# A change to a kernel

A Trainium2 kernel in raw Bass. Each change is traced through the code before it is run; then its result is given, and at the end why.

## The inputs

From the reference program:

~~~python
kernel_name = 'mk_gnn_ffn_d2_gnn_r8_7b97f5'
~~~

The reference program's inputs, by name, type and shape:

~~~text
x: float32 [1250, 512]
src: int32 [41250]
dst: int32 [41250]
edge_type_32: int32 [41250]
edge_weight1: float32 [41250, 1]
L0_gnn_bases: float32 [8, 512, 512]
L0_gnn_w_comp: float32 [32, 8]
L0_gnn_h_bias: float32 [512]
L0_ffn_w_gating: float32 [512, 16]
L0_ffn_w1: float32 [16, 512, 256]
L0_ffn_w2: float32 [16, 256, 512]
L1_gnn_wc: float32 [512, 512]
L1_gnn_wn: float32 [512, 512]
L1_gnn_bias: float32 [512]
L1_ffn_expert_weights: float32 [512, 2]
L1_ffn_expert_indices: int32 [512, 2]
L1_ffn_w1: float32 [8, 512, 256]
L1_ffn_w2: float32 [8, 256, 512]
~~~

## The kernel

This version passes the check below. Parts that the changes do not touch are left out, as marked.

~~~python
import concourse.bass as bass
from concourse import mybir
from contextlib import ExitStack
P = 128
N = 1250
F = 512
NF = F // P
NT = -(-N // P)
LAST = N - (NT - 1) * P
NP = NT * P
HALF = NT // 2
E = 41250
NREL, NBASE = 32, 8
# ... lines 14 to 16 left out
T1, EX1, TOPK, H1 = 512, 8, 2, 256
TT1 = T1 // P
EPS = 1e-5
BCH = 6
NB = -(-E // (P * BCH))
NCH = NB * BCH
TCOL = NCH + BCH
WIN = 8
W = -(-N // WIN) * WIN + WIN
PITCH = 8
ROWS = 108
RT = NCH // ROWS
THIRD = NCH // 3
CSTEP = 9
GRP = 3
WINN = 16
NGRP = BCH // GRP
PARTS = 3
NPITCH = 4
N_AHEAD = 6
N_PER = 4
EXC = EX0 - 4
# ... lines 39 to 44 stand in the diff
i32 = mybir.dt.int32
ALU = mybir.AluOpType
ACT = mybir.ActivationFunctionType
AX = mybir.AxisListType
ds = bass.ds
assert N_AHEAD + N_PER * EXC == NB and EXC % 2 == 0 and N_PER == 4 and N_AHEAD % 2 == 0
TURN = [0, 4, 8, 14, 3 * NT]
TBANK = [1, 4, 5]
TILE_AT = [6, 12, 17, 23, 28, 34, 39, 45, 50, NB]
SLOTS_ON = 3
SLOTW = P + WIN
SLOT = NF * NBASE * SLOTW
REACH = 2 * P
FAR = 4096.0
STEP, NSTEP, FW = 249, 5, REACH + WIN
def low_tile(n):
    return sum(s <= n for s in TILE_AT)
def begin(t):
    return BCH * TILE_AT[t] + 2 if t < NT - 1 else NCH
def base_at(t, k):
    return begin(t) + k * (begin(t + 1) - begin(t)) // NBASE
BESIDE = {base_at(t_, k_): (t_, k_) for t_ in range(NT - 1) for k_ in range(NBASE)}
# ... lines 67 to 70 left out
def rows(t):
    return P if t < NT - 1 else LAST
def cols(t):
    return min(P, W - t * P)
def build(nc, x, src_cols, dst_cols, wgt_cols, etype, dst_rows, bases, w_comp, h_bias, w_gating, f0_w1, f0_w2,
          wc, wn, g1_bias, x_weights, x_indices, f1_w1, f1_w2, out):
    xs_d = nc.dram_tensor("xs_d", (N, PARTS * F), bf16).ap()
# ... lines 78 to 80 left out
    with ExitStack() as ctx:
# ... lines 82 to 95 left out
        XG = BCH * PARTS * F // 2
        MID = XG + TCOL * PARTS * NBASE // 2
        with nc.sbuf_tensor("mid", [P, MID], f32) as mid:
# ... lines 99 to 102 left out
        def b(at, n):
            return big[:, at:at + n]
        ring = b(0, SLOTS_ON * SLOT + SLOT // 16)
        bases_s = [b(13056 + 2048 * k if k < 4 else 28000 + 2048 * (k - 4), 2048).rearrange("p (k f) -> p k f", k=NF) for k in range(NBASE)]
        def slot(t):
            return b((t % SLOTS_ON) * SLOT, SLOT)
        def slot3(t):
            return slot(t).rearrange("p (q w) -> p q w", w=SLOTW)
# ... lines 111 to 113 left out
        xin = [xin9[:, t] for t in range(NT - 1)] + [b(38368, F)]
        xs = b(13056, PARTS * NT * F // 2).bitcast(bf16).rearrange("p (t s f) -> p t s f", s=PARTS, f=F)
        onet = [b(at, EP // 2).bitcast(bf16) for at in (20736, 22880, 24608)]
        wgt = b(26336, TCOL)
# ... lines 118 to 124 left out
        dst_i = b(10624, TCOL).bitcast(i32)
        iota_i = b(10954, P).bitcast(i32)
        inv = b(22464, NCH)
        gaps = b(38880, NCH)
        lo_n, lo_at, up_at = b(39204, NCH), b(39528, NCH), b(39852, NCH)
        reach = b(27530, NCH)
        top3 = b(39852, NCH // GRP)
        zrow = b(21248, F)
# ... lines 133 to 139 left out
        away, base_v, col_v, col_w, fresh = [b(8704 + NCH * k, NCH) for k in range(5)]
        xg = mid[:, 0:XG].bitcast(bf16).rearrange("p (j s f) -> p j s f", j=BCH, s=PARTS)
        coef = mid[:, XG:XG + TCOL * PARTS * NBASE // 2].bitcast(bf16).rearrange("p (s c b) -> p s c b", s=PARTS, b=NBASE)
        cb = sb("cb", [P, 2, PARTS, BCH, NBASE, WIN], bf16)
        oh = sb("oh", [P, 2, BCH, WIN], bf16)
        rel = sb("rel", [P, TCOL])
        basef = sb("basef", [P, TCOL])
        basei = sb("basei", [1, NB * PITCH], i32)
        src_i = sb("src_i", [P, NCH + 2 * BCH], i32)
        dstf = sb("dstf", [P, TCOL])
# ... lines 150 to 160 left out
        wc4 = sb("wc4", [P, NBASE])
        wpart = sb("wpart", [P, PARTS, NBASE], bf16)
        qmask = sb("qmask", [P, 4])
        wbd = sb("wbd", [P, PARTS, 4, NBASE], bf16)
# ... lines 165 to 191 left out
        nT = big[:, 10240:10240 + UH * W].rearrange("p (u w) -> p u w", w=W)
        adj = big[:, 22880:22880 + NT * NP].rearrange("p (t u) -> p t u", u=NP)
        y2 = big[:, 35680:35680 + 6 * F].rearrange("p (j f) -> p j f", f=F)
        xh3 = big[:, 5120:10240].rearrange("p (t f) -> p t f", f=F)
        xT3 = big[:, 10240:11264].rearrange("p (s k n) -> p s k n", s=2, k=NF)
        beta_s = big[:, 15360:20480].rearrange("p (t f) -> p t f", f=F)
        ulo, uhi, reln = basef, dstf, rel
        base3 = sb("base3", [P, NB * NGRP])
        base3i = basei[:, 0:NB * NPITCH]
        wcs = m(0, 2048).rearrange("p (k f) -> p k f", k=NF)
        wns = m(2048, 2048).rearrange("p (k f) -> p k f", k=NF)
        cnt = sb("cnt", [P, UH])
        rcnt = sb("rcnt", [P, UH])
        w1s = [m(4096 + 2048 * s, 1024) for s in range(2)]
        w2s = [m(5120 + 2048 * s, 1024) for s in range(2)]
        xh4 = big[:, 5120:5120 + TT1 * F].rearrange("p (t f) -> p t f", f=F)
        hT1 = big[:, 12288:12288 + 4 * T1].rearrange("p (s k n) -> p s k n", s=2, k=2)
        ei = sb("ei", [P, TT1, TOPK], i32)
        ew = sb("ew", [P, TT1, TOPK])
        ef = big[:, 11300:11300 + TT1 * TOPK].rearrange("p (t k) -> p t k", k=TOPK)
        comb = big[:, 11400:11400 + TT1 * EX1].rearrange("p (t e) -> p t e", e=EX1)
# ... lines 213 to 219 stand in the diff
        exp_req exp_done mask_ready places slots_ready zrow_ready xe_zero slot_set x1_in
        xe_in0 xe_in1 xe_tp xe_out w1_in0 w1_in1 w2_in0 w2_in1 up relu down y_out y_st0 y_st1 y2_used
        n_zero n_oh n_c n_mm n_acc n_round n_ready tr tr_outa tr_outv xh3_ready alpha alpha_out beta beta_out wc_in wn_in gbias_in tp3 tp3_out
        gm g_out x4_ready tp4 tp4_high tp4_out w_high0 w_high1 w_low0 w_low1 h_high h_low up1 gelu down1 y1_used moe_in out_st dve""".split()
        S = {n: sem(n) for n in names}
        x_in = [sem(f"x_in{k}") for k in range(4)]
        et_in = [sem(f"etype_in{k}") for k in range(3)]
        base_in = [sem(f"base_in{k}") for k in range(NBASE)]
        g = [sem(f"gather{j}") for j in range(BCH)]
        gy = [sem(f"gather_out{j}") for j in range(6)]
        block = ctx.enter_context(nc.Block())
        def window_rounds(eng, k):
            eng.wait_ge(S["rounds_ready"], 1)
            return eng.value_load(rounds_i[0:1, k:k + 1], min_val=k, max_val=W // WIN)
        @block.sync
        def _(sp):
            sp.dma_start(dstr_i[0:ROWS, :, :], dst_rows.rearrange("(t p) e -> p t e", p=ROWS)).then_inc(S["rows_in"], 16)
            for k in range(3):
                sp.dma_start(xin9[:, 3 * k:3 * k + 3, :], x[3 * k * P:(3 * k + 3) * P, :].rearrange("(t p) f -> p t f", p=P)).then_inc(x_in[k], 16)
            sp.dma_start(xin[NT - 1][0:LAST, :], x[(NT - 1) * P:N, :]).then_inc(x_in[3], 16)
# ... lines 240 to 247 stand in the diff
                if n < NBASE:
                    sp.dma_start(bases_s[n], bases[n].rearrange("(k p) f -> p k f", p=P)).then_inc(base_in[n], 16)
                if n == 2:
                    sp.dma_start(hb[:], h_bias.to_broadcast([P, F])).then_inc(S["hb_in"], 16)
                    sp.dma_start(wg[:, :, :], w_gating.rearrange("(k p) e -> p k e", p=P)).then_inc(S["gate_in"], 16)
                    sp.dma_start(x1_d[N:NP, :], zrow[0:NP - N, :]).then_inc(S["xe_zero"], 16)
                if n >= Z_FROM:
                    z = n - Z_FROM
                    sp.dma_start(xe_d[z * ST:(z + 1) * ST, :], zrow[0:ST, :]).then_inc(S["xe_zero"], 16)
                for t in range(NT):
                    if n == min(TILE_AT[t] + 1, NB - 1):
                        if t >= 2:
                            sp.wait_ge(S["xt_used"], t - 1)
                        sp.dma_start(xt[0:rows(t), t % 2, :], x[t * P:t * P + rows(t), :]).then_inc(S[f"xt_in{t % 2}"], 16)
            sp.wait_ge(S["rows_done"], 1)
            for e in range(2):
                sp.dma_start(w1r[e], f0_w1[e].rearrange("(k p) h -> p k h", p=P)).then_inc(S[f"w1_in{e}"], 16)
                sp.dma_start(w2r[e], f0_w2[e].rearrange("(k p) f -> p k f", p=P)).then_inc(S[f"w2_in{e}"], 16)
            sp.wait_ge(S["tile_out0"], 16 * HALF)
            sp.wait_ge(S["tile_out1"], 16 * HALF)
            sp.dma_start(x1[:, 0:NT - 1, :], x1_d[0:(NT - 1) * P, :].rearrange("(t p) f -> p t f", p=P)).then_inc(S["x1_in"], 16)
            sp.dma_start(x1[0:LAST, NT - 1, :], x1_d[(NT - 1) * P:N, :]).then_inc(S["x1_in"], 16)
# ... lines 270 to 290 left out
            for e in range(EX1):
# ... lines 292 to 298 left out
                if e == 1:
                    sp.wait_ge(S["g_out"], NT)
                    sp.dma_start(out[T1:(NT - 1) * P, :].rearrange("(t p) f -> p t f", p=P), x1[:, TT1:NT - 1, :]).then_inc(S["out_st"], 16)
                    sp.dma_start(out[(NT - 1) * P:N, :], x1[0:LAST, NT - 1, :]).then_inc(S["out_st"], 16)
            for t in range(TT1):
                sp.wait_ge(S["y1_used"], TT1 * (EX1 - 1) + t + 1)
                sp.dma_start(out[t * P:(t + 1) * P, :], x1[:, t, :]).then_inc(S["out_st"], 16)
            sp.wait_ge(S["out_st"], 16 * (2 + TT1))
        @block.gpsimd
        def _(pool):
            nc.gpsimd.iota(iota_i[:], pattern=[[1, P]], base=0, channel_multiplier=0).then_inc(S["consts"], 1)
            nc.gpsimd.iota(part_i[:, 0:1], pattern=[[1, 1]], base=0, channel_multiplier=1).then_inc(S["consts"], 1)
            pool.dma_start(src_i[:, 0:NCH], src_cols[:, 0:NCH]).then_inc(S["src_in"], 16)
            pool.dma_start(src_i[:, NCH:NCH + 2 * BCH], src_cols[:, 0:2 * BCH]).then_inc(S["src_in"], 16)
            pool.dma_start(dst_i[:], dst_cols).then_inc(S["edges_in"], 16)
            pool.dma_start(wgt[:], wgt_cols).then_inc(S["edges_in"], 16)
            for k in range(NT):
                ch = slice(BCH * (TILE_AT[k - 1] if k else 0), BCH * TILE_AT[k])
                nc.gpsimd.memset(lo_n[:, ch], float(k * P))
                nc.gpsimd.memset(lo_at[0:1, ch], float((k % SLOTS_ON) * SLOT))
                nc.gpsimd.memset(up_at[0:1, ch], float(((k + 1) % SLOTS_ON - k % SLOTS_ON) * SLOT - P))
                near = ch.start + (BCH if k else 0)
                if k:
# ... lines 322 to 331 stand in the diff
                    pool.wait_ge(S["mm_done"], n * BCH + j + 1)
                    pool.nop(nofuse=True)
                    pool.indirect_dma_start(xg[:, j].rearrange("p s f -> p (s f)"), None, xs_d,
                                            bass.IndirectOffsetOnAxis(idx[:, h, j:j + 1], 0)).then_inc(g[j], 16)
            with pool.Fori(0, NB // 2) as i:
                for h in range(2):
                    gathers(i * 2 + h, h)
            extra = window_rounds(pool, 0)
            with pool.If(extra > 0):
                pool.wait_ge(S["tile_out0"], 16 * HALF)
                pool.wait_ge(S["tile_out1"], 16 * HALF)
                with pool.Fori(0, extra) as r:
                    with pool.Fori(0, NSTEP) as w:
                        with pool.Fori(0, NB // 2) as i:
                            for h in range(2):
                                gathers(r * (NSTEP * NB) + w * NB + i * 2 + h + NB, h)
                        for u in range(2):
                            pool.dma_start(xt[:, u, :], x1_d[ds(w * STEP + u * P, P), :]).then_inc(S["x_rows"], 16)
                        pool.wait_ge(S["x_added"], r * (2 * NSTEP) + w * 2 + 2)
                        pool.nop(nofuse=True)
                        for u in range(2):
                            pool.dma_start(x1_d[ds(w * STEP + u * P, P), :], xo[:, u, :]).then_inc(S["x_stored"], 16)
                        pool.wait_ge(S["x_stored"], r * (32 * NSTEP) + w * 32 + 32)
                for t in range(NT):
                    if t >= 2:
                        pool.wait_ge(S["re_ready"], t - 1)
                    pool.dma_start(xt[0:rows(t), t % 2, :], x1_d[t * P:t * P + rows(t), :]).then_inc(S[f"re_in{t % 2}"], 16)
            pool.end_ifs()
            pool.wait_ge(S["xe_zero"], 16 * (ZPART + 1))
            for k in range(2):
                pool.wait_ge(S["slots_ready"], k + 1)
                for t in range(NT):
                    pool.indirect_dma_start(xe_d, bass.IndirectOffsetOnAxis(slot_i[0:rows(t), k, t:t + 1], 0), xh2[0:rows(t), t, :], None,
                                            bounds_check=SLOTS - 1, oob_is_err=False).then_inc(S["slot_set"], 16)
            def expert_rows(e, h):
                pool.dma_start(xer[:, ds(3 * h, 3), :], xe_d[ds(e * CAP, CAP), :].rearrange("(s p) f -> p s f", p=ST)).then_inc(S[f"xe_in{h}"], 16)
            pool.wait_ge(S["slot_set"], 16 * 2 * NT)
            for e in range(2):
                expert_rows(e, e)
            with pool.Fori(1, EX0 // 2) as i:
                for h in range(2):
                    pool.wait_ge(S["xe_tp"], 6 * i + 3 * h - 3)
                    expert_rows(i * 2 + h, h)
            pool.wait_ge(S["y_st0"], 16 * EX0 // 2)
            pool.wait_ge(S["y_st1"], 16 * EX0 // 2)
            pool.wait_ge(S["up"], EX0)
            for n in range(2 * NT):
                if n >= 6:
                    pool.wait_ge(S["y2_used"], n - 5)
                pool.indirect_dma_start(y2[:, n % 6, :], None, ye_d, bass.IndirectOffsetOnAxis(slot_i[:, 2 + n % 2, n // 2:n // 2 + 1], 0)).then_inc(gy[n % 6], 16)
        @block.scalar
        def _(act):
            roots = [0]
            def root(a, b):
                roots[0] += 1
                act.wait_ge(S["std_req"], roots[0])
# ... lines 388 to 419 stand in the diff
            def coef_middle(k):
                act.wait_ge(S["coef_r"], k + 1)
# ... lines 422 to 431 stand in the diff
            def tile_columns(t):
                act.wait_ge(S["tp"], t + 1)
                if t >= 2:
                    act.wait_ge(S["logits"], t - 1)
                nc.scalar.copy(xT[:, t % 2, :, 0:rows(t)], ps[7][:].rearrange("p (k n) -> p k n", k=NF)[:, :, 0:rows(t)]).then_inc(S["tp_out"], 1)
            def tile_logits(t):
                act.wait_ge(S["logits"], t + 1)
                nc.scalar.copy(lgs[:, t, :], ps[7][:, 0:EX0]).then_inc(S["lg_out"], 1)
            def tile_stored(t):
                root(t, t + 1)
                if t + SLOTS_ON < NT:
                    act.wait_ge(S["folded"], t + 1)
                    nc.scalar.memzero(slot(t)).then_inc(S["slot_zero"], 1)
                act.wait_ge(S["xt_used"], t + 1)
                act.dma_start(x1_d[t * P:t * P + rows(t), :], xo[0:rows(t), t % 2, :]).then_inc(S[f"tile_out{t % 2}"], 16)
            for n in range(NB):
                for t in range(NT - 1):
# ... lines 449 to 454 stand in the diff
                    coef_middle(n // 2)
                for t in range(NT - 2):
                    if n == rows_at(t) // BCH + 1:
                        tile_columns(t)
                        tile_logits(t)
            tile_columns(NT - 2)
            tile_logits(NT - 2)
            tile_stored(NT - 1)
            tile_columns(NT - 1)
            tile_logits(NT - 1)
            extra = window_rounds(act, 0)
            with act.If(extra > 0):
                with act.Fori(0, extra) as r:
                    with act.Fori(0, NSTEP) as w:
                        with act.Fori(0, NB // 2) as i:
                            for h in range(2):
                                next_rows(r * (NSTEP * NB) + w * NB + i * 2 + h + NB, h, i * (2 * BCH) + (h + 2) * BCH)
                for t in range(NT):
                    act.wait_ge(S["re_req"], t + 1)
                    nc.scalar.activation(std[:, t:t + 1], mv[:, t:t + 1, 1], ACT.Sqrt, bias=eps[:]).then_inc(S["re_done"], 1)
                    act.wait_ge(S["re_tp"], t + 1)
                    nc.scalar.copy(xT[:, t % 2, :, 0:rows(t)], ps[7][:].rearrange("p (k n) -> p k n", k=NF)[:, :, 0:rows(t)]).then_inc(S["re_tp_out"], 1)
# ... lines 477 to 482 left out
            nc.scalar.memzero(big[:, 10240:10240 + UH * W]).then_inc(S["n_zero"], 1)
# ... lines 484 to 499 left out
            act.wait_ge(S["tile_out0"], 16 * HALF)
            act.wait_ge(S["tile_out1"], 16 * HALF)
# ... lines 502 to 528 left out
            def own_columns(t):
# ... lines 530 to 532 left out
                nc.scalar.copy(xT3[:, t % 2, :, 0:rows(t)], ps[t % 2][:].rearrange("p (k n) -> p k n", k=NF)[:, :, 0:rows(t)]).then_inc(S["tp3_out"], 1)
            def neighbour_out(t):
                act.wait_ge(S["beta"], t + 1)
                nc.scalar.copy(beta_s[0:rows(t), t, :], ps[6 + t % 2][0:rows(t), :]).then_inc(S["beta_out"], 1)
            for t in range(NT):
                root(t, t + 1)
# ... lines 539 to 556 left out
            root(0, TT1)
# ... lines 558 to 576 left out
        def _(pe):
# ... lines 578 to 585 left out
            pe.wait_ge(S["wbd_ready"], 1)
            def coefficients(k):
                pe.wait_ge(S["onet_ready"], k + 1)
                for u in range(3):
                    n = 3 * k + u
                    if n >= 2:
                        pe.wait_ge(S["coef_out"], n - 1)
                    for j in range(CSTEP):
                        for s in range(PARTS):
                            ins = MM(ps[6 + n % 2][:, j * 32:(j + 1) * 32], onet[k][:, (u * CSTEP + j) * P:(u * CSTEP + j + 1) * P],
                                     wbd[:, s].rearrange("p q b -> p (q b)"), start=s == 0, stop=s == PARTS - 1)
                    ins.then_inc(S["coef_mm"], 1)
            def products(n, h, j, built):
# ... lines 599 to 602 left out
                for f in range(NF):
                    for s in range(PARTS):
                        for c in range(PARTS - s):
                            ins = MM(ps[j][:, f * 64:(f + 1) * 64], xg[:, j, s, f * P:(f + 1) * P],
                                     cb[:, h, c, j].rearrange("p b w -> p (b w)"),
                                     start=s + c == 0, stop=s == PARTS - 1)
                ins.then_inc(S["mm_done"], 1)
            def tile_product(t, base):
                bank = ps[6] if t < NT - 1 else ps[0]
                if base == 0:
# ... lines 613 to 617 left out
                    if t == 0:
                        pe.wait_ge(S["coef_out"], 9)
                if t == 0:
                    pe.wait_ge(base_in[base], 16)
                for k in range(NF):
                    ins = MM(bank[0:rows(t), :], slot3(t)[:, k * NBASE + base, 0:rows(t)], bases_s[base][:, k, :],
# ... lines 624 to 626 left out
            def transpose_tile(t):
# ... lines 628 to 630 left out
                for k in range(NF):
                    ins = nc.tensor.transpose(ps[7][:, k * P:k * P + rows(t)], xh2[0:rows(t), t, k * P:(k + 1) * P], ident[0:rows(t), 0:rows(t)])
# ... lines 633 to 640 left out
            coefficients(0)
            for n in range(NB):
# ... lines 643 to 652 left out
                if n in (0, 2):
                    coefficients(n // 2 + 1)
# ... lines 655 to 663 left out
            with pe.If(extra > 0):
# ... lines 665 to 678 left out
                for t in range(NT):
# ... lines 680 to 682 left out
                    for k in range(NF):
                        ins = nc.tensor.transpose(ps[7][:, k * P:k * P + rows(t)], xh2[0:rows(t), t, k * P:(k + 1) * P], ident[0:rows(t), 0:rows(t)])
# ... lines 685 to 789 left out
            def neighbour_product(t):
# ... lines 791 to 793 left out
                for k in range(NF):
                    ins = MM(ps[6 + t % 2][0:rows(t), :], xT3[:, t % 2, k, 0:rows(t)], wns[:, k, :], start=k == 0, stop=k == NF - 1)
                ins.then_inc(S["beta"], 1)
            def own_product(t):
                if t >= 2:
                    pe.wait_ge(S["alpha_out"], t - 1)
                for k in range(NF):
                    ins = MM(ps[2 + t % 2][0:rows(t), :], xT3[:, t % 2, k, 0:rows(t)], wcs[:, k, :], start=k == 0, stop=k == NF - 1)
                ins.then_inc(S["alpha"], 1)
            for t in range(NT):
# ... lines 804 to 806 left out
                for k in range(NF):
                    ins = nc.tensor.transpose(ps[t % 2][:, k * P:k * P + rows(t)], xh3[0:rows(t), t, k * P:(k + 1) * P], ident[0:rows(t), 0:rows(t)])
# ... lines 809 to 818 left out
            for t in range(NT):
                if t >= 6:
                    pe.wait_ge(S["g_out"], t - 5)
                for u in range(NT):
                    ins = MM(ps[t % 6][0:rows(t), :], adj[0:rows(u), u, t * P:t * P + rows(t)], beta_s[0:rows(u), u, :], start=u == 0, stop=u == NT - 1)
# ... lines 824 to 861 left out
        def _(dve):
            V = nc.vector
            chain = [0]
            def link(ins):
                chain[0] += 1
                ins.then_inc(S["dve"], 1)
                dve.wait_ge(S["dve"], chain[0])
            roots = [0]
            def moments(t, src):
                link(V.bn_stats(stats[0:rows(t), :], src))
                link(V.bn_aggr(mv[0:rows(t), t, :], stats[0:rows(t), :]))
            def inverse_std(a, b):
                roots[0] += 1
                V.engine_nop().then_inc(S["std_req"], 1)
                dve.wait_ge(S["std_done"], roots[0])
                link(V.reciprocal(rstd[:, a:b], std[:, a:b]))
            def normalize(t, dst, src):
                return V.tensor_scalar(dst, src, mv[0:rows(t), t, 0:1], rstd[0:rows(t), t:t + 1], ALU.subtract, ALU.mult)
# ... lines 880 to 883 left out
            dve.wait_ge(S["consts"], 2)
# ... lines 885 to 887 left out
            V.tensor_copy(part[:], part_i[:]).then_inc(S["part_ready"], 1)
            dve.wait_ge(S["part_ready"], 1)
# ... lines 890 to 893 left out
            link(V.tensor_copy(dstr[0:ROWS], dstr_i[0:ROWS]))
            link(V.scalar_tensor_tensor(out=dstm[0:ROWS], in0=dstr[0:ROWS], scalar=float(N), in1=dstr[0:ROWS], op0=ALU.is_lt, op1=ALU.mult))
            link(V.tensor_reduce(mins[:, 0, :], dstr[0:ROWS], AX.X, ALU.min))
            link(V.tensor_reduce(mins[:, 1, :], dstm[0:ROWS], AX.X, ALU.max))
            link(V.tensor_copy(minb[:, :, :], mins[:, 0, :].unsqueeze(2).to_broadcast([ROWS, RT, P])))
            V.tensor_copy(maxb[:, :, :], mins[:, 1, :].unsqueeze(2).to_broadcast([ROWS, RT, P])).then_inc(S["base_mm"], 1)
            def coefficients(k):
                for u in range(3):
                    n = k * 3 + u
                    dve.wait_ge(S["coef_mm"], n + 1)
                    at_ = slice(u * 4 * CSTEP, (u + 1) * 4 * CSTEP)
                    ws = slice(k * THIRD + u * 4 * CSTEP, k * THIRD + (u + 1) * 4 * CSTEP)
                    V.tensor_tensor(coeff[:, at_, :], ps[6 + n % 2][:, 0:CSTEP * 32].rearrange("p (c b) -> p c b", b=NBASE),
                                    wgt[:, ws].unsqueeze(2).to_broadcast([P, 4 * CSTEP, NBASE]), ALU.mult).then_inc(S["coef_out"], 1)
            def coef_rest(k):
                dve.wait_ge(S["coef_h"], k + 1)
                V.tensor_tensor(coeff, coeff, coef[:, 0, k * THIRD:(k + 1) * THIRD], ALU.subtract).then_inc(S["coef_r"], 1)
            def coef_low(k):
                dve.wait_ge(S["coef_m"], k + 1)
                link(V.tensor_tensor(coef[:, 2, k * THIRD:(k + 1) * THIRD], coeff, coef[:, 1, k * THIRD:(k + 1) * THIRD], ALU.subtract))
            def tile_moments(t):
# ... lines 915 to 926 stand in the diff
                dve.wait_ge(S["split_h"], t + 1)
# ... lines 928 to 998 stand in the diff
            def columns(table, at, n, top):
                return nc.values_load_multi_w_load_instructions(
                    table[0:1, ds(at, n)], engines=(mybir.EngineType.DVE,), min_val=0, max_val=top,
                    skip_runtime_bounds_check_because="the table is clamped to the accumulators")[1]
            def build_c(b, h, n):
                V.tensor_tensor(oh[:, h], rel[:, ds(b * BCH, BCH)].unsqueeze(2).to_broadcast([P, BCH, WIN]), io8, ALU.is_equal).then_inc(S["oh_done"], 1)
                dve.wait_ge(S["oh_done"], n + 1)
                for s in range(PARTS):
                    ins = V.tensor_tensor(cb[:, h, s], oh[:, h].unsqueeze(2).to_broadcast([P, BCH, NBASE, WIN]),
                                          coef[:, s, ds(b * BCH, BCH), :].unsqueeze(3).to_broadcast([P, BCH, NBASE, WIN]), ALU.mult)
                ins.then_inc(S["c_ready"], 1)
            def add_window(n, j, a):
                dve.wait_ge(S["mm_done"], n * BCH + j + 1 + BCH)
                dve.wait_ge(S["acc_done"], n * BCH + j + BCH)
                V.tensor_tensor(a, ps[j][:, 0:256].rearrange("p (fb w) -> p fb w", w=WIN), a, ALU.add).then_inc(S["acc_done"], 1)
            def fold(t):
                dve.wait_ge(S["acc_done"], BCH + BCH * TILE_AT[t])
                a = slot3(t + 1)[:, :, 0:WIN]
                V.tensor_tensor(a, slot3(t)[:, :, P:SLOTW], a, ALU.add).then_inc(S["folded"], 1)
                dve.wait_ge(S["folded"], t + 1)
            def tile_rows(t):
                r_ = rows(t)
# ... lines 1021 to 1024 left out
                if t >= 2:
                    dve.wait_ge(S[f"tile_out{t % 2}"], 16 * (t // 2))
                V.tensor_tensor(xo_, (ps[6] if t < NT - 1 else ps[0])[0:r_, :], xt_, ALU.add).then_inc(S["xt_used"], 1)
                dve.wait_ge(S["xt_used"], t + 1)
                moments(t, xo_)
                inverse_std(t, t + 1)
                normalize(t, xh2[0:r_, t, :], xo_).then_inc(S["tile_ready"], 1)
            def rounds_known():
                top = lo_at
                link(V.tensor_tensor(top, gaps, basef[:, 0:NCH], ALU.add))
                link(V.tensor_reduce(base3[:], basef[:, 0:NCH].rearrange("p (g c) -> p g c", c=GRP), AX.X, ALU.min))
                link(V.tensor_reduce(top3[:], top.rearrange("p (g c) -> p g c", c=GRP), AX.X, ALU.max))
                link(V.tensor_tensor(top3[:], top3[:], base3[:], ALU.subtract))
                link(V.tensor_reduce(gap[:, 1:2], top3[:], AX.X, ALU.max))
                link(V.tensor_reduce(gap[:, 0:1], gaps, AX.X, ALU.max))
                link(V.tensor_copy(gap_i[:], gap[:]))
                link(V.tensor_single_scalar(gap_i[:, 0:1], gap_i[:, 0:1], 3, ALU.logical_shift_right))
                link(V.tensor_single_scalar(gap_i[:, 1:2], gap_i[:, 1:2], 4, ALU.logical_shift_right))
                link(V.tensor_copy(gap[:], gap_i[:]))
                link(V.tensor_reduce(top3[:, 0:1], inv, AX.X, ALU.max))
                link(V.scalar_tensor_tensor(out=top3[:, 0:1], in0=gap[:, 0:1], scalar=1.0, in1=top3[:, 0:1], op0=ALU.is_ge, op1=ALU.max))
                link(V.tensor_scalar(gap[:], gap[:], 1.0, None, ALU.add))
# ... lines 1047 to 1062 stand in the diff
                    add_window(n, j, ring[:, ds(col[j], SLOT)].rearrange("p (q w) -> p q w", w=SLOTW)[:, :, 0:WIN])
                    for t in range(NT - 1):
                        if n * BCH + j == rows_at(t):
                            tile_rows(t)
                if n in (2, 4):
                    coef_low(n // 2)
                if n in (0, 2):
# ... lines 1070 to 1075 stand in the diff
            extra = window_rounds(dve, 0)
            with dve.If(extra > 0):
                V.tensor_single_scalar(fresh, inv, 0.0, ALU.is_equal)
                dve.drain()
                with dve.Fori(0, extra) as r:
                    V.tensor_single_scalar(base_v, basef[:, 0:NCH], float(STEP * NSTEP - 1), ALU.min)
                    V.tensor_copy(col_v, basef[:, 0:NCH])
                    with dve.Fori(0, NSTEP) as w:
                        dve.drain()
                        V.tensor_single_scalar(away, base_v, 0.0, ALU.is_lt)
                        V.tensor_tensor(rel[:, 0:NCH], dstf[:, 0:NCH], basef[:, 0:NCH], ALU.subtract)
                        V.memset(b(0, NF * NBASE * FW), 0.0)
                        dve.drain()
                        V.scalar_tensor_tensor(out=away, in0=base_v, scalar=float(STEP), in1=away, op0=ALU.is_ge, op1=ALU.add)
                        dve.drain()
                        V.tensor_tensor(away, away, fresh, ALU.add)
                        dve.drain()
                        V.scalar_tensor_tensor(out=rel[:, 0:NCH], in0=away, scalar=FAR, in1=rel[:, 0:NCH], op0=ALU.mult, op1=ALU.add)
                        V.scalar_tensor_tensor(out=col_w[0:1, :], in0=away[0:1, :], scalar=0.0, in1=col_v[0:1, :], op0=ALU.is_equal, op1=ALU.mult)
                        dve.drain()
                        V.tensor_copy(column_table, col_w[0:1, :].rearrange("o (b j) -> o b j", j=BCH))
                        V.tensor_single_scalar(base_v, base_v, -float(STEP), ALU.add)
# ... lines 1098 to 1100 left out
                        with dve.Fori(0, NB // 2) as i:
                            for h in range(2):
# ... lines 1103 to 1105 left out
                                col = columns(basei, c * PITCH, BCH, REACH)
# ... lines 1107 to 1113 left out
                    V.tensor_single_scalar(basef[:, 0:NCH], basef[:, 0:NCH], float(WIN), ALU.add)
                    V.memset(fresh, 0.0)
                    dve.drain()
                for t in range(NT):
                    r_ = rows(t)
# ... lines 1119 to 1131 left out
            relf = reln[:, 0:NCH].rearrange("p (g c) -> p g c", c=GRP)
            link(V.memset(reln[:, NCH:TCOL], 0.0))
            link(V.tensor_tensor(relf, dstf[:, 0:NCH].rearrange("p (g c) -> p g c", c=GRP), base3[:].unsqueeze(2).to_broadcast([P, NCH // GRP, GRP]), ALU.subtract))
            link(V.tensor_single_scalar(usrc, src_i[:, 0:TCOL], P - 1, ALU.bitwise_and))
            link(V.tensor_single_scalar(hsrc, src_i[:, 0:TCOL], 7, ALU.logical_shift_right))
# ... lines 1137 to 1146 left out
            link(V.tensor_scalar(sm(15), sm(15), float(N), None, ALU.is_lt))
            dve.wait_ge(S["lg_out"], NT)
            V.engine_nop().then_inc(S["rows_done"], 1)
            lg = lgs
            link(V.tensor_reduce(sm(0), lg, AX.X, ALU.max))
            V.tensor_tensor(G(1), lg, bc(sm(0)), ALU.subtract).then_inc(S["exp_req"], 1)
# ... lines 1153 to 1240 left out
            def combine(t):
                r_ = rows(t)
# ... lines 1243 to 1249 left out
                V.engine_nop().then_inc(S["std_req"], 1)
            def norm3(t):
# ... lines 1252 to 1254 left out
                normalize(t, xh3[0:rows(t), t, :], x1[0:rows(t), t, :]).then_inc(S["xh3_ready"], 1)
            def add_alpha(t):
                dve.wait_ge(S["alpha"], t + 1)
                V.tensor_tensor(x1[0:rows(t), t, :], ps[2 + t % 2][0:rows(t), :], x1[0:rows(t), t, :], ALU.add).then_inc(S["alpha_out"], 1)
            for n in range(0, TURN[1], 2):
                adjacency(n)
            link(V.tensor_reduce(cnt[:], nT[:, :, 0:N], AX.X, ALU.add))
# ... lines 1262 to 1276 left out
            for t in range(NT):
                ins = V.tensor_tensor(x1[0:rows(t), t, :], x1[0:rows(t), t, :], gbias[0:rows(t), :], ALU.add)
            link(ins)
            def low(dst, src, high, done):
                V.tensor_tensor(dst, src, high.bitcast(f32), ALU.subtract).then_inc(done, 1)
# ... lines 1282 to 1286 left out
            def graph_out(t):
                r_ = rows(t)
# ... lines 1289 to 1299 left out
            for t in range(TT1):
                dve.wait_ge(S["tp4_high"], t + 1)
                cols_t = slice(t * P, (t + 1) * P)
# ... lines 1303 to 1327 left out
def kernel(**inputs):
# ... lines 1329 to 1336 left out
    arrays = {
        "x": a["x"],
        "src_cols": np.ascontiguousarray(padded(a["src"], TCOL, 0).T),
        "dst_cols": np.ascontiguousarray(padded(a["dst"], TCOL, N).T),
        "wgt_cols": np.ascontiguousarray(padded(a["edge_weight1"], TCOL, 0).T),
        "etype": padded(a["edge_type_32"], NCH, 0).reshape(NCH // 4, 4, P).transpose(1, 0, 2).reshape(4, NCH * P // 4),
        "dst_rows": padded(a["dst"], NCH, N),
# ... lines 1344 to 1352 left out
    out = nc.dram_tensor("out", (N, F), f32, kind="ExternalOutput").ap()
# ... lines 1354 to 1356 left out
~~~

## The check

Each version is built for the chip and then run in the instruction-level simulator with its race detector on. The run must end, and the outputs must be finite and agree with the reference within bounds. A version can fail by a data race, a semaphore race, a deadlock, NaN or inf, wrong values, a read of memory that it has not written, or a refusal by the build. The simulator fills memory that was never written with NaN and refuses most reads of bytes that still belong to an earlier tile. The race detector takes semaphore waits and drains, with what follows from them, as order. Queue order serves between TensorE's matmuls and transposes, except in the row-tile case below; on another engine it does not order a compute instruction's write after an earlier compute instruction's read, whatever the distance. It also counts as data races, when nothing orders them, two engines on one PSUM bank and 32-partition quadrant, reads included; two matmuls from different row tiles of one tiling mode into one bank and quadrant; and two Pool instructions in which different Q7 cores both read or both write the same 16 partitions, the cores being counted from each operand's start partition. A wait on an engine's compute instruction covers its earlier compute instructions. Most reads of SBUF or PSUM bytes last written under another tensor's name are refused, padding included.

## Change 1, to the kernel above

~~~diff
--- before.py
+++ after.py
@@ -39,6 +39,7 @@
 NOSLOT = 8192.0
 X4_AT, H4_AT, W4_AT = 7168, 22880, 35680
 UH = NT
+GROUPS = [0, 3, 6, NT]
 f32 = mybir.dt.float32
 f32r = mybir.dt.float32r
 bf16 = mybir.dt.bfloat16
@@ -213,7 +214,7 @@
         combt = big[:, 11500:11500 + TT1 * TOPK * EX1].rearrange("p (t k e) -> p t k e", k=TOPK, e=EX1)
         ps = [ctx.enter_context(nc.psum_tensor(f"ps{i}", [P, 512], f32)) for i in range(8)]
         names = """src_in edges_in rows_in w_in hb_in
-        consts norm_ready normed split_h split_r split_m xs_ready_v xs_ready_p xs_out tables part_ready wbd_ready onet_ready
+        consts norm_ready normed split_h split_r split_m xs_ready xs_out tables part_ready wbd_ready onet_ready
         coef_mm coef_out coef_h coef_r coef_m base_mm base_known rounds_ready scratch_free ring_zero slot_zero oh_done c_ready mm_done acc_done folded idx_ready
         tile_mm xt_in0 xt_in1 xt_used tile_ready tile_out0 tile_out1 std_req std_done gate_in tp tp_out logits lg_out rows_done
         x_agg x_sums x_rows x_added x_stored re_in0 re_in1 re_req re_done re_ready re_tp re_tp_out re_logits re_lg
@@ -240,8 +241,13 @@
             for k in range(3):
                 for q in range(4):
                     sp.dma_start(etb[k][32 * q:32 * q + 32, :], etype[q:q + 1, k * EP:(k + 1) * EP].to_broadcast([32, EP])).then_inc(et_in[k], 16)
+            for a, z in ((0, 5), (5, 8), (8, 9)):
+                sp.wait_ge(S["xs_ready"], z)
+                sp.dma_start(xs_d[a * P:z * P, :].rearrange("(t p) f -> p t f", p=P), xs[:, a:z].rearrange("p t s f -> p t (s f)")).then_inc(S["xs_out"], 16)
+            sp.wait_ge(S["xs_ready"], NT)
+            sp.dma_start(xs_d[(NT - 1) * P:N, :], xs[0:LAST, NT - 1].rearrange("p s f -> p (s f)")).then_inc(S["xs_out"], 16)
             sp.wait_ge(S["scratch_free"], 1)
-            sp.wait_ge(S["xs_out"], 48)
+            sp.wait_ge(S["xs_out"], 64)
             sp.wait_ge(S["zrow_ready"], 1)
             for n in range(NB):
                 sp.wait_ge(S["mm_done"], BCH + n * BCH)
@@ -322,10 +328,7 @@
                     nc.gpsimd.memset(reach[:, ch.start:near], float(P))
                 ins = nc.gpsimd.memset(reach[:, near:ch.stop], float(REACH))
             ins.then_inc(S["tables"], 1)
-            for t in (1, 3, 5, 7):
-                pool.wait_ge(S["split_m"], t + 1)
-                nc.gpsimd.tensor_tensor(xs[0:rows(t), t, 2], xin[t][0:rows(t), :], xs[0:rows(t), t, 1], ALU.subtract).then_inc(S["xs_ready_p"], 1)
-            pool.wait_ge(S["xs_out"], 48)
+            pool.wait_ge(S["xs_out"], 64)
             def gathers(n, h):
                 pool.wait_ge(S["idx_ready"], n + 1)
                 for j in range(BCH):
@@ -388,32 +391,24 @@
                 nc.scalar.activation(std[:, a:b], mv[:, a:b, 1], ACT.Sqrt, bias=eps[:]).then_inc(S["std_done"], 1)
             for q in range(4):
                 act.dma_start(wc4[32 * q:32 * q + 32, :], w_comp).then_inc(S["w_in"], 16)
-            nc.scalar.memzero(b(0, 2 * SLOT)).then_inc(S["ring_zero"], 1)
             def middle(t):
                 act.wait_ge(S["split_r"], t + 1)
                 nc.scalar.copy(xs[0:rows(t), t, 1], xin[t][0:rows(t), :]).then_inc(S["split_m"], 1)
             for t in range(NT):
-                if t % HALF == 0:
-                    root(t, t + HALF)
-                    act.wait_ge(S["norm_ready"], t // HALF + 1)
+                for k in range(3):
+                    if t == GROUPS[k]:
+                        root(t, GROUPS[k + 1])
+                        act.wait_ge(S["norm_ready"], k + 1)
                 nc.scalar.activation(xin[t][0:rows(t), :], xin[t][0:rows(t), :], ACT.Identity, bias=shift[0:rows(t), t:t + 1], scale=rstd[0:rows(t), t:t + 1]).then_inc(S["normed"], 1)
                 act.wait_ge(S["normed"], t + 1)
                 nc.scalar.copy(xs[0:rows(t), t, 0], xin[t][0:rows(t), :]).then_inc(S["split_h"], 1)
-                if t % HALF:
+                if t:
                     middle(t - 1)
-                if t % HALF == HALF - 1:
-                    middle(t)
-                if t == HALF + 1:
-                    act.wait_ge(S["xs_ready_v"], 3)
-                    act.wait_ge(S["xs_ready_p"], 2)
-                    act.dma_start(xs_d[0:HALF * P, :].rearrange("(t p) f -> p t f", p=P), xs[:, 0:HALF].rearrange("p t s f -> p t (s f)")).then_inc(S["xs_out"], 16)
+            middle(NT - 1)
             act.wait_ge(S["src_in"], 32)
             for h in range(2):
                 nc.scalar.copy(idx[:, h, :], src_i[:, h * BCH:(h + 1) * BCH]).then_inc(S["idx_ready"], 1)
-            act.wait_ge(S["xs_ready_v"], 6)
-            act.wait_ge(S["xs_ready_p"], 4)
-            act.dma_start(xs_d[HALF * P:(NT - 1) * P, :].rearrange("(t p) f -> p t f", p=P), xs[:, HALF:NT - 1].rearrange("p t s f -> p t (s f)")).then_inc(S["xs_out"], 16)
-            act.dma_start(xs_d[(NT - 1) * P:N, :], xs[0:LAST, NT - 1].rearrange("p s f -> p (s f)")).then_inc(S["xs_out"], 16)
+            nc.scalar.memzero(slot(0)).then_inc(S["ring_zero"], 1)
             def coef_high(k):
                 act.wait_ge(S["coef_out"], 3 * k + 3)
                 nc.scalar.copy(coef[:, 0, k * THIRD:(k + 1) * THIRD], coeff).then_inc(S["coef_h"], 1)
@@ -422,10 +417,7 @@
                 nc.scalar.copy(coef[:, 1, k * THIRD:(k + 1) * THIRD], coeff).then_inc(S["coef_m"], 1)
             coef_high(0)
             coef_middle(0)
-            act.wait_ge(S["scratch_free"], 1)
-            nc.scalar.memzero(zrow).then_inc(S["zrow_ready"], 1)
-            act.wait_ge(S["base_known"], 1)
-            nc.scalar.memzero(slot(2)).then_inc(S["ring_zero"], 1)
+            nc.scalar.memzero(slot(1)).then_inc(S["ring_zero"], 1)
             def next_rows(n, h, ahead):
                 act.wait_ge(S["mm_done"], n * BCH + 2 * BCH)
                 nc.scalar.copy(idx[:, h, :], src_i[:, ds(ahead, BCH)]).then_inc(S["idx_ready"], 1)
@@ -449,6 +441,11 @@
                     if n == rows_at(t) // BCH:
                         tile_stored(t)
                 next_rows(n, n % 2, (n + 2) * BCH)
+                if n == 0:
+                    act.wait_ge(S["base_known"], 1)
+                    nc.scalar.memzero(slot(2)).then_inc(S["ring_zero"], 1)
+                    act.wait_ge(S["scratch_free"], 1)
+                    nc.scalar.memzero(zrow).then_inc(S["zrow_ready"], 1)
                 if n in (1, 3):
                     coef_high(n // 2 + 1)
                 if n in (2, 4):
@@ -915,12 +912,12 @@
                 if t % 3 == 0:
                     dve.wait_ge(x_in[t // 3], 16)
                 moments(t, xin[t][0:rows(t), :])
-                if t % HALF == HALF - 1:
+                if t + 1 in GROUPS:
                     V.engine_nop().then_inc(S["std_req"], 1)
-            def half_ready(half):
+            def group_ready(k):
                 roots[0] += 1
                 dve.wait_ge(S["std_done"], roots[0])
-                at_ = slice(HALF * half, HALF * half + HALF)
+                at_ = slice(GROUPS[k], GROUPS[k + 1])
                 link(V.reciprocal(rstd[:, at_], std[:, at_]))
                 V.scalar_tensor_tensor(out=shift[:, at_], in0=mv[:, at_, 0], scalar=-1.0, in1=rstd[:, at_], op0=ALU.mult, op1=ALU.mult).then_inc(S["norm_ready"], 1)
             def rest(t):
@@ -928,71 +925,72 @@
                 V.tensor_tensor(xin[t][0:rows(t), :], xin[t][0:rows(t), :], xs[0:rows(t), t, 0], ALU.subtract).then_inc(S["split_r"], 1)
             def lowest(t):
                 dve.wait_ge(S["split_m"], t + 1)
-                V.tensor_tensor(xs[0:rows(t), t, 2], xin[t][0:rows(t), :], xs[0:rows(t), t, 1], ALU.subtract).then_inc(S["xs_ready_v"], 1)
+                V.tensor_tensor(xs[0:rows(t), t, 2], xin[t][0:rows(t), :], xs[0:rows(t), t, 1], ALU.subtract).then_inc(S["xs_ready"], 1)
             def relations(k):
                 dve.wait_ge(et_in[k], 64)
                 V.tensor_scalar(onet[k], etb[k], part[:, 1:2], None, ALU.is_equal).then_inc(S["onet_ready"], 1)
-            for t in range(6):
+            def part_bits(k):
+                link(V.tensor_copy(wpart[:, k, :], wc4[:]))
+                if k < 2:
+                    link(V.tensor_tensor(wc4[:], wc4[:], wpart[:, k, :], ALU.subtract))
+            def own_low(t):
+                rest(t + 1)
+                lowest(t)
+            column_table = basei[:].rearrange("o (b j) -> o b j", j=PITCH)[:, :, 0:BCH]
+            for t in range(3):
                 tile_moments(t)
-            half_ready(0)
+            tile_moments(3)
+            group_ready(0)
+            tile_moments(4)
+            tile_moments(5)
+            rest(0)
+            group_ready(1)
             tile_moments(6)
+            own_low(0)
             tile_moments(7)
-            rest(0)
+            own_low(1)
             tile_moments(8)
-            rest(1)
+            own_low(2)
             tile_moments(9)
-            rest(2)
-            lowest(0)
+            own_low(3)
+            group_ready(2)
+            own_low(4)
             dve.wait_ge(S["w_in"], 64)
-            link(V.tensor_copy(wpart[:, 0, :], wc4[:]))
-            link(V.tensor_tensor(wc4[:], wc4[:], wpart[:, 0, :], ALU.subtract))
-            link(V.tensor_copy(wpart[:, 1, :], wc4[:]))
-            rest(3)
-            link(V.tensor_tensor(wc4[:], wc4[:], wpart[:, 1, :], ALU.subtract))
-            link(V.tensor_copy(wpart[:, 2, :], wc4[:]))
+            for k in range(PARTS):
+                part_bits(k)
             for k in range(PARTS):
                 ins = V.tensor_tensor(wbd[:, k], wpart[:, k, :].unsqueeze(1).to_broadcast([P, 4, NBASE]),
                                       qmask[:].unsqueeze(2).to_broadcast([P, 4, NBASE]), ALU.mult)
             ins.then_inc(S["wbd_ready"], 1)
-            rest(4)
-            lowest(2)
-            half_ready(1)
-            lowest(4)
+            own_low(5)
             dve.wait_ge(S["edges_in"], 32)
             link(V.tensor_copy(dstf[:], dst_i[:]))
             dve.wait_ge(S["base_mm"], 2)
             link(V.tensor_copy(basef[:, 0:NCH], ps[5][:, 0:NCH]))
-            rest(5)
+            own_low(6)
             link(V.tensor_tensor(gaps, ps[4][:, 0:NCH], basef[:, 0:NCH], ALU.subtract))
             dve.wait_ge(S["tables"], 1)
             link(V.tensor_tensor(lo_n, basef[:, 0:NCH], lo_n, ALU.subtract))
-            rest(6)
+            own_low(7)
             link(V.tensor_single_scalar(inv, lo_n, 0.0, ALU.is_lt))
+            own_low(8)
+            lowest(9)
+            link(V.memset(coef[:, :, NCH:TCOL, :], 0.0))
+            relations(0)
             link(V.tensor_tensor(reach, lo_n, reach, ALU.is_ge))
             link(V.tensor_tensor(inv, inv, reach, ALU.add))
             link(V.memset(rel[:, NCH:TCOL], FAR))
-            rest(7)
             link(V.tensor_tensor(rel[:, 0:NCH], dstf[:, 0:NCH], basef[:, 0:NCH], ALU.subtract))
             link(V.scalar_tensor_tensor(out=rel[:, 0:NCH], in0=inv, scalar=FAR, in1=rel[:, 0:NCH], op0=ALU.mult, op1=ALU.add))
-            rest(8)
+            coefficients(0)
             link(V.scalar_tensor_tensor(out=lo_n[0:1, :], in0=inv[0:1, :], scalar=0.0, in1=lo_n[0:1, :], op0=ALU.is_equal, op1=ALU.mult))
             link(V.scalar_tensor_tensor(out=up_at[0:1, :], in0=lo_n[0:1, :], scalar=float(P), in1=up_at[0:1, :], op0=ALU.is_ge, op1=ALU.mult))
-            rest(9)
-            lowest(6)
+            dve.wait_ge(S["coef_out"], 3)
+            coef_rest(0)
             link(V.tensor_tensor(lo_n[0:1, :], lo_n[0:1, :], lo_at[0:1, :], ALU.add))
-            column_table = basei[:].rearrange("o (b j) -> o b j", j=PITCH)[:, :, 0:BCH]
             V.tensor_tensor(column_table, lo_n[0:1, :].rearrange("o (b j) -> o b j", j=BCH), up_at[0:1, :].rearrange("o (b j) -> o b j", j=BCH),
                             ALU.add).then_inc(S["base_known"], 1)
             dve.wait_ge(S["base_known"], 1)
-            lowest(8)
-            lowest(9)
-            link(V.memset(coef[:, :, NCH:TCOL, :], 0.0))
-            for k in range(3):
-                relations(k)
-            coefficients(0)
-            dve.wait_ge(S["coef_out"], 3)
-            V.engine_nop().then_inc(S["scratch_free"], 1)
-            coef_rest(0)
             coef_low(0)
             dve.sem_inc(S["acc_done"], BCH)
             io8 = iota[:, 0:WIN].unsqueeze(1).to_broadcast([P, BCH, WIN])
@@ -1047,16 +1045,18 @@
                 link(V.tensor_tensor(gap[:, 0:1], gap[:, 0:1], top3[:, 0:1], ALU.mult))
                 V.tensor_copy(rounds_i[:], gap[0:1, :]).then_inc(S["rounds_ready"], 1)
             build_c(0, 0, 0)
-            dve.wait_ge(S["ring_zero"], 1)
+            dve.wait_ge(S["ring_zero"], 2)
             for n in range(NB):
                 build_c(n + 1, 1 - n % 2, n + 1)
+                if n == 0:
+                    relations(1)
                 col = columns(basei, n * PITCH, BCH, 2 * SLOT + P)
                 for t in range(NT - 1):
                     if n == TILE_AT[t]:
                         fold(t)
                     if n == TILE_AT[t] + 1:
                         if t == 0:
-                            dve.wait_ge(S["ring_zero"], 2)
+                            dve.wait_ge(S["ring_zero"], 3)
                         elif t + SLOTS_ON - 1 < NT:
                             dve.wait_ge(S["slot_zero"], t)
                 for j in range(BCH):
@@ -1070,6 +1070,10 @@
                     coefficients(n // 2 + 1)
                 if n in (1, 3):
                     coef_rest(n // 2 + 1)
+                if n == 0:
+                    relations(2)
+                    dve.wait_ge(S["onet_ready"], 3)
+                    V.engine_nop().then_inc(S["scratch_free"], 1)
                 if n == 5:
                     rounds_known()
             tile_rows(NT - 1)
~~~

### Trace

1. The hunks, in order.
- Constants: `GROUPS = [0, 3, 6, NT]`, with NT = 10.
- Semaphore names: `xs_ready_v` and `xs_ready_p` merge into `xs_ready`.
- SP: four stores from `xs` to `xs_d`, gated on `xs_ready` 5, 8, 9 and 10; the `xs_out` wait goes from 48 to 64.
- Pool: four subtractions into `xs[..., 2]` removed; `xs_out` wait 64.
- ACT start: zeroing of slots 0 and 1 moved later; roots taken at t = 0, 3, 6; `middle(t - 1)` at every t > 0; stores removed.
- ACT after `coef_middle(0)`: `slot(1)` zeroed; `slot(2)` and `zrow` go into loop trip n = 0.
- DVE moments: `std_req` at group ends; `half_ready` becomes `group_ready`.
- DVE prologue: reordered around `own_low`; `relations(1)`, `relations(2)` and `scratch_free` move into trip n = 0.
- DVE loop: `ring_zero` waits become 2 and 3.

2. SP stores. DVE's `lowest(t)` is now the only incrementer of `xs_ready`, and the prologue calls it for t = 0 to 9 in order. The ranges 0:5, 5:8, 8:9 and the last 98 rows cover N = 1250, and each store waits for its last tile number plus one. Does this also cover the ACT-written parts of `xs`? `lowest(t)` waits `split_m` at t+1, and `rest(t)` waits `split_h` at t+1, so yes. Four stores give 4 x 16 = 64, the value both SP and Pool wait for. Closed.

3. Group counters. `if t + 1 in GROUPS` holds for t = 2, 5, 9, so `std_req` reaches 1, 2, 3. ACT calls `root` at t = 0, 3, 6, waiting for 1, 2, 3, and its Sqrt activations make `std_done` 1, 2, 3. `group_ready(k)` waits for `std_done` at 1, 2, 3. The totals agree; the order of the waits across the two queues still has to be followed.

4. DVE queue by hand, first part:
- moments 0, 1, 2, with `std_req` = 1 after tile 2;
- moments 3;
- `group_ready(0)`: wait `std_done` >= 1, then `norm_ready` = 1;
- moments 4 and 5, with `std_req` = 2;
- `rest(0)`: wait `split_h` >= 1, then `split_r` = 1;
- `group_ready(1)`: wait `std_done` >= 2;
- moments 6;
- `own_low(0)`, whose first call is `rest(t + 1)`, that is `rest(1)`, giving `split_r` = 2.

So `rest(1)` stands after the wait for `std_done` >= 2.

5. ACT queue by hand, first part:
- t = 0: `root(0, 3)` waits `std_req` >= 1 and makes `std_done` = 1; wait `norm_ready` >= 1; normalise; `split_h` = 1. `if t:` is false.
- t = 1: normalise, `split_h` = 2, then `middle(0)`: wait `split_r` >= 1. DVE's `rest(0)` supplies that; `split_m` = 1.
- t = 2: normalise, `split_h` = 3, then `middle(1)`: `act.wait_ge(S["split_r"], t + 1)` with t = 1, so wait `split_r` >= 2.
- t = 3: `root(3, 6)` would wait `std_req` >= 2 and make `std_done` = 2.

So the instruction that makes `std_done` 2 stands behind a wait for `split_r` >= 2.

6. Do these two waits close a cycle? ACT, in `middle(1)` at t = 2, needs `split_r` = 2, which comes only from `rest(1)`. DVE reaches `rest(1)` only after `group_ready(1)`, which needs `std_done` = 2. That comes only from ACT's second `root`, at t = 3, after `middle(1)`. Each waits for the other.

Could something else raise either counter? In the printed code `split_r` is incremented only in `rest`, and `std_done` only in `root`. A seed like `dve.sem_inc(S["acc_done"], BCH)` is printed for neither. The replaced order needed none: its `middle` calls up to tile 4 all preceded ACT's root at t = 5, and DVE issued `rest(0)` to `rest(4)` before `half_ready(1)`, so the same two counters were met without a seed.

Could queue behaviour step past a wait? The Trainium skill describes the ScalarE and VectorE queues as strict FIFO, so neither a later Sqrt nor a later subtraction overtakes a blocked one. The cycle stands on every schedule.

7. Is the tiles' indexing read correctly? `own_low(t)` is `rest(t + 1)` then `lowest(t)`; the only bare `rest` is `rest(0)`. The text after `rest(0)` is `group_ready(1)`, `tile_moments(6)`, `own_low(0)`. `middle(t - 1)` with t = 2 is `middle(1)`, whose wait value is 1 + 1 = 2. `GROUPS[1]` is 3, so no root lies at t = 1 or t = 2. The reading holds.

8. The third group, for comparison: before `group_ready(2)`, DVE has issued `rest(1)` to `rest(4)`, so `split_r` would be 5. ACT's root at t = 6 comes after `middle(4)` at t = 5, which needs 5. That boundary is satisfied exactly. At the second boundary `middle(1)` needs 2 while only 1 has been issued, so that one is short by one.

9. What the stall blocks: `xs_ready` stays at 0, because `lowest(0)` follows `rest(1)` in `own_low(0)`. SP therefore stops at `xs_ready` >= 5, and Pool at `xs_out` >= 64. No other engine can release ACT or DVE.

10. Ring zeroing, briefly. ACT increments `ring_zero` after `slot(0)` and `slot(1)` before its loop, so the wait for 2 could be met; the wait for 3 is at n = 7, after ACT's n = 0 zeroing. Does `slot(2)`, columns 8704 to 13056, still hold live scratch? `dst_i` and `iota_i` lie there; `dst_i` is read before `base_known`, and `iota_i`'s reader is left out. The placement of `etb` is left out too, while `relations(2)` now reads it after `base_known`; whether that is a conflict cannot be settled from the printed lines.

11. `zrow`, columns 21248 to 21760, lies inside `onet[0]` (20736 to 22464). PE's reads are behind `coef_mm`, which DVE waited for in `coefficients(0)`, and `scratch_free` follows on DVE. ACT waits for `scratch_free` before zeroing `zrow`. Closed. For trip n = 0, `coefficients(1)` on PE needs `onet_ready` >= 2; `relations(1)` comes before DVE's windows, so no second cycle appears there.

12. Weighing. The stores, counter totals and `zrow` hold. One unseen placement leaves a possible conflict at `slot(2)`, but that code lies far beyond the prologue stall. The cycle between `middle(1)` on ACT and `group_ready(1)` on DVE is certain, occurs in the first microseconds and does not depend on data. The forecast is that the version hangs there before any edge work starts.

Verdict before the run: it deadlocks (chance of passing: 2 in 100).

### Result

The version deadlocked.

~~~text
DeadlockException: Deadlock detected!
simulate(): machine quiescent with 21 timeline(s) still parked — deadlock:
  core 0 I-13156: parked on SemWait { wait: SyncWait { sync_type: semaphore, id: 142, ant_name: Some("std_done"), wait_mode: sem_ge_imm, wait_value: Some(2), wait_reg: None }, receive_overhead_ns: 7 }
  core 0 I-1693: parked on SemWait { wait: SyncWait { sync_type: semaphore, id: 115, ant_name: Some("wbd_ready"), wait_mode: sem_ge_imm, wait_value: Some(1), wait_reg: None }, receive_overhead_ns: 12 }
  core 0 I-386: parked on SemWait { wait: SyncWait { sync_type: semaphore, id: 112, ant_name: Some("xs_out"), wait_mode: sem_ge_imm, wait_value: Some(64), wait_reg: None }, receive_overhead_ns: 8 }
  core 0 I-70: parked on SemWait { wait: SyncWait { sync_type: semaphore, id: 111, ant_name: Some("xs_ready"), wait_mode: sem_ge_imm, wait_value: Some(5), wait_reg: None }, receive_overhead_ns: 0 }
  core 0 I-879: parked on SemWait { wait: SyncWait { sync_type: semaphore, id: 109, ant_name: Some("split_r"), wait_mode: sem_ge_imm, wait_value: Some(2), wait_reg: None }, receive_overhead_ns: 8 }
[cut]
~~~

## Trying a fix

Steps 4 to 6 found it: `std_done` at 2 is DVE's wait in `group_ready(1)`, and `split_r` at 2 is ACT's in `middle(1)`. `xs_ready` 5, `xs_out` 64 and `wbd_ready` 1 follow from it. `own_low(0)` must precede `group_ready(1)`.

~~~diff
--- before.py
+++ after.py
@@ -945,7 +945,7 @@
             tile_moments(5)
             rest(0)
+            own_low(0)
             group_ready(1)
             tile_moments(6)
-            own_low(0)
             tile_moments(7)
             own_low(1)
~~~

`rest(1)` needs `split_h` 2 and `lowest(0)` needs `split_m` 1; ACT supplies both before its second root. `middle(1)` then finds `split_r` 2. The third group already had its five rests, and every counter total stays the same. The remaining risk is a fault that the stall hid, chiefly the left-out placement of `etb`, which `relations(2)` reads after `slot(2)` may be zeroed. The separate `scratch_free` guard makes that conflict less likely. Chance of passing: 83 in 100.

The patched version passed the check.

The patch cures the cycle and keeps the three groups; the patched version was not run on a chip. Moving all of `own_low(0)` also puts `lowest(0)` ahead of the second group's reciprocal, though only `rest(1)` was needed there. The try's "separate `scratch_free` guard" does not cover `slot(2)`: ACT zeroes it after `base_known` and waits for `scratch_free` only afterwards. The pass shows no conflict with `etb`, whose placement is left out.

## Why change 1 failed

The rule is in the code: a blocked wait holds everything behind it on its engine, and the answer to a request must not need work that the asking engine has queued behind its wait for that answer. The Trainium skill calls the ScalarE and VectorE queues strict FIFO, so a chip would hang too (not run).

Before the change, the `middle` calls ahead of ACT's second root needed only `rest(0)` to `rest(4)`, all ahead of `half_ready(1)`. After it, `middle(1)` stands ahead of that root, while `rest(1)` stands behind `group_ready(1)`.

The trace in hindsight. The forecast was right. Step 6 decided it, by following the waits of steps 4 and 5 in queue order; step 9's stalls at 5 and 64 appear as well.

Step 10's doubt about `slot(2)` and `etb` rested on left-out lines. The patched version keeps that placement and passes, so the check finds no conflict there. Step 12's "first microseconds" is a guess that no printed time supports.

To carry over. When a change regroups a handshake between two in-order engines, write both queues out as lists of waits and increments, and check at each group boundary that the engine which answers a request is not itself waiting for work that the asking engine has queued behind its wait for the answer. Work queued after the request but before that wait is safe if what it waits for is supplied before the answer, as `rest(1)` is in the patched order. Equal totals on each semaphore do not show this.
